# A change to a kernel

A Trainium2 kernel in raw Bass. Each change is traced through the code before it is run; then its result is given, and at the end why.

## The inputs

From the reference program:

~~~python
kernel_name = 'mk_xattn_ffn_d2_seqx_r8_4cc5ed'
~~~

The reference program's inputs, by name, type and shape:

~~~text
x: float32 [32, 128, 128]
ctx_1024: float32 [32, 128, 128]
mask_BxSxS2_ik1: int32 [32, 128, 128]
L0_xattn_Wq: float32 [128, 128]
L0_xattn_Wk: float32 [128, 128]
L0_xattn_Wv: float32 [128, 128]
L0_xattn_Wo: float32 [128, 128]
L0_ffn_W1: float32 [512, 128]
L0_ffn_b1: float32 [512]
L0_ffn_W2: float32 [128, 512]
L0_ffn_b2: float32 [128]
L1_xattn_Wq: float32 [128, 128]
L1_xattn_bq: float32 [128]
L1_xattn_Wk: float32 [32, 128]
L1_xattn_bk: float32 [32]
L1_xattn_Wv: float32 [32, 128]
L1_xattn_bv: float32 [32]
L1_xattn_Wo: float32 [128, 128]
L1_xattn_bo: float32 [128]
L1_xattn_ln_g: float32 [128]
L1_xattn_ln_b: float32 [128]
L1_ffn_wg_red: float32 [16, 128]
L1_ffn_wg: float32 [8, 16]
L1_ffn_w1: float32 [8, 128, 512]
L1_ffn_b1: float32 [8, 512]
L1_ffn_w2: float32 [8, 512, 128]
L1_ffn_b2: float32 [8, 128]
~~~

## The kernel

This version passes the check below. Parts that the changes do not touch are left out, as marked.

~~~python
from contextlib import ExitStack
from functools import partial
import numpy as np
import concourse.bass as bass
from concourse import mybir
ALU = mybir.AluOpType
ACT = mybir.ActivationFunctionType
AX = mybir.AxisListType
F32 = mybir.dt.float32
BF16 = mybir.dt.bfloat16
F16 = mybir.dt.float16
I32 = mybir.dt.int32
B, S, D = 32, 128, 128
HEADS, DK = 16, 8
KV1 = 4
FF = 512
FC = FF // 128
EXPERTS, GATE = 8, 16
# ... lines 19 to 42 left out
RW = 2 * D + 4
SCORE_AT, TOKEN_AT = 2 * D, 2 * D + 1
TOKENS = B * S
BLOCKS = B + EXPERTS - 1
DUMMIES = BLOCKS - B
REGION = TOKENS + 128
TURNS = 3
LAST = B + 6
BIG_ROUND = 12582912.0
def build(nc, a, out):
    ctx = ExitStack()
    with ctx:
        def sb(name, shape, dt=F32):
            return ctx.enter_context(nc.sbuf_tensor(name, shape, dt))
        sems = {}
        def sem(name):
            if name not in sems:
                sems[name] = ctx.enter_context(nc.semaphore(name))
            return sems[name]
        def count(value):
            return max(value, 0) if isinstance(value, int) else value
        SCORE = ctx.enter_context(nc.psum_tensor("score", [128, 2, 512], F32))
        SCORET = ctx.enter_context(nc.psum_tensor("scoreT", [128, 2, 512], F32))
        bank = [SCORE[:, 0, :], SCORE[:, 1, :], SCORET[:, 0, :], SCORET[:, 1, :]]
        bank += [ctx.enter_context(nc.psum_tensor(f"bank{i}", [128, 512], F32)) for i in range(4, 8)]
        PVOUT = bank[4]
        MAXT = bank[7][:, 264:328].bitcast(BF16)
        XNT, VAL = bank[5][:, 0:PAIR], bank[5][:, PAIR:2 * PAIR]
        HEADED = bank[5][:, 0:HEADS * HALF]
        QK = bank[6]
        OUTT, OUTP, OUTX = bank[7][:, 0:128], bank[7][:, 136:264], bank[7][:, 128:264]
        SUMS, FOLD = bank[7][:, 328:330], bank[7][:, 376:512]
        RANKS = bank[4][:, 256:256 + 2 * EXPERTS]
        BASE = bank[6][:, PAIR:PAIR + 2 * EXPERTS]
        XR = sb("XR", [128, B, RW])
        X = XR[:, :, D:2 * D]
        LX = XR[:, :, D - EXPERTS:2 * D]
        LOGITS = XR[:, :, D - EXPERTS:D]
        eye = sb("eye", [128, 128])
        eyeb = sb("eyeb", [128, 128], BF16)
        ones = sb("ones", [128, 128])
        warm = sb("warm", [128, 1])
        negI = sb("negI", [128, 128], BF16)
        upper = sb("upper", [128, 128], BF16)
        cosT = sb("cosT", [128, 128])
        sinT = sb("sinT", [128, 128])
        W0 = sb("W0", [128, 6, 128])
        W1Q = sb("W1Q", [128, 128])
        W1K = sb("W1K", [128, 128])
        W1V = sb("W1V", [128, 32])
        W1X = sb("W1X", [128, EXPERTS + 128])
        W1OT = sb("W1OT", [128, 128])
        W1G = sb("W1G", [128, EXPERTS + 128])
        lnb = sb("lnb", [128, 128])
        bob = sb("bob", [128, 128])
        bias1 = sb("bias1", [128, EXPERTS + 128])
        Wcp = sb("Wcp", [128, EXPERTS])
        Wc = sb("Wc", [128, EXPERTS])
        cols = sb("cols", [128, 8])
        rowsb = sb("rowsb", [128, 3, 128])
# ... lines 103 to 114 stand in the diff
        mask = sb("mask", [128, BODY, 128], BF16)
        swapped = sb("swapped", [128, BODY, 128], BF16)
        xst = sb("xst", [128, B, 6])
        xmv = sb("xmv", [128, B, 2])
        xrs = sb("xrs", [128, B])
        powers = sb("powers", [128, 9])
        xn = sb("xn", [128, 2, 128])
        xnT = sb("xnT", [128, PAIR])
        xsh = sb("xsh", [128, B])
        xsd = sb("xsd", [128, B])
        rotA = [sb(f"rotA{i}", [128, PAIR]) for i in range(2)]
        rotB = [sb(f"rotB{i}", [128, PAIR]) for i in range(2)]
        full = [sb(f"full{i}", [128, PAIR]) for i in range(2)]
        rest = [sb(f"rest{i}", [128, PAIR]) for i in range(2)]
        pieces = [sb(f"pieces{i}", [128, 2 * 3, PAIR], BF16) for i in range(3)]
        stack = [sb(f"stack{i}", [128, HEADS // 2, 2, PAIR], BF16) for i in range(3)]
        Qs = [s[:, :, 0, :] for s in stack]
        Ks = [s[:, :, 1, :] for s in stack]
        Vc = sb("Vc", [128, BODY, HEADS * VCOL])
        negmax = sb("negmax", [128, 2, 2, HEADS // 2])
        negrest = sb("negrest", [128, 2, HEADS // 2])
        negp = sb("negp", [128, 2, DK, HEADS // 2], BF16)
        negpT = [sb(f"negpT{i}", [128, 128], BF16) for i in range(2)]
        P32 = sb("P32", [128, QUARTERS, 512])
        outs = sb("outs", [128, 2, 128])
        rden = sb("rden", [128, HEADS])
        onorm = sb("onorm", [128, 128])
        ostat = sb("ostat", [128, 6])
        omv = sb("omv", [128, BODY, 2])
        orstd = sb("orstd", [128, BODY])
        oT = sb("oT", [128, 128])
        fxn = sb("fxn", [128, 2, 2, 128])
        fstats = sb("fstats", [128, 2, 2, 6])
        fmv = sb("fmv", [128, 2, 2, 2])
        frstd = sb("frstd", [128, 2, 2])
        fxnT = sb("fxnT", [128, 2, PAIR])
# ... lines 151 to 163 stand in the diff
        mstats = sb("mstats", [128, B, 6])
        mmv = sb("mmv", [128, B, 2])
        mrstd = sb("mrstd", [128, B])
        mshift = sb("mshift", [128, B])
        spent = P32[:].rearrange("p c n -> p (c n)")
        past = spent[0:1, 0:2 * BLOCKS * EXPERTS].rearrange("p (i n e) -> p i n e", i=2, e=EXPERTS)
        lg = sb("lg", [128, TURNS, 2, EXPERTS])
        ex = sb("ex", [128, TURNS, 2, EXPERTS])
        cand = sb("cand", [128, 2, EXPERTS])
        product = sb("product", [128, 2, EXPERTS])
        chosen = sb("chosen", [128, TURNS, 2, EXPERTS], F16)
        both = sb("both", [128, EXPERTS], F16)
        sums = sb("sums", [128, TURNS, EXPERTS], F16)
        regions = sb("regions", [128, EXPERTS])
        top = sb("top", [128, 3, B])
        sloti = sb("sloti", [128, B], I32)
        first = sb("first", [128, 3, EXPERTS + 1])
        blank = sb("blank", [128, EXPERTS, RW])
        zero = blank[:, 0, 0:2 * D]
        nothing = blank[:, 0, 0:PAIR // 2].bitcast(BF16)
        blk = sb("blk", [1, BLOCKS])
        steps = sb("steps", [1, EXPERTS])
        place = sb("place", [1, 3, BLOCKS])
        base = sb("base", [1, BLOCKS], I32)
        ends = sb("ends", [1, EXPERTS], I32)
        expert = sb("expert", [1, BLOCKS], I32)
        before = sb("before", [128, 128], F16)
        onesh = sb("onesh", [128, 128], F16)
        rows_d = nc.dram_tensor("expert_rows", [(EXPERTS + 1) * REGION, RW], F32, kind="Internal").ap()
        xd = a["x"].rearrange("b s d -> s b d")
        maskd = a["mask"].rearrange("b q k -> q b k")
        ctxd = a["ctxT"]
        first_loads = [
            (eye[:], a["eye"]), (W0[:], a["W0"].rearrange("n e m -> e n m")), (cosT[:], a["cosT"]), (sinT[:], a["sinT"]),
            (eyeb[:], a["eyeb"]),
        ]
        other_loads = [
            (wgr[:], a["wg"]), (negI[:], a["negI"]), (upper[:], a["upper"]),
            (W1Q[:], a["W1Q"]), (W1K[:], a["W1K"]), (W1V[:], a["W1V"]),
            (W1X[:, EXPERTS:], a["W1O"]), (W1OT[:], a["W1OT"]), (cols[:, 0:5], a["cols"]),
            (rowsb[:, 0, 0:32], a["bv"].partition_broadcast(128)),
            (rowsb[:, 1, :], a["bo"].partition_broadcast(128)),
            (rowsb[:, 2, :], a["b2"].partition_broadcast(128)),
            (F1b[:], a["F1b"]), (WGR[:], a["WGR"]), (rank[:], a["rank"].partition_broadcast(128)),
            (before[:], a["before"]), (blk[:], a["blk"].rearrange("(o n) -> o n", o=1)),
# ... lines 209 to 217 stand in the diff
        FIRST_LOADED, LOADED, EXPERTS_LOADED = 16 * len(first_loads), 16 * (len(other_loads) + len(late_loads)), 16 * len(expert_loads)
        def rows_of(tile, s):
            return tile[s:s + 15 * STRIDE + 1:STRIDE]
        def both_pieces(b, s):
            q, k = QSLOT[s], 3 + KSLOT[s]
            return pieces[b][:, q:k + 1:k - q, :]
        body = {}
        def run(step, t):
            body["i"] = t // BODY
            step(t, t % BODY)
        def run_early(step, p):
            if isinstance(p, int) and p >= PAIRS - EARLY:
                run(step, p - (PAIRS - EARLY) - AHEAD)
        def body_loop(eng, step, first=-AHEAD, before=None, end=B + 3):
            for t in range(first, BODY):
                if before and t in before:
                    before[t]()
                run(step, t)
            with eng.Fori(1, NB) as i:
                body["i"] = i
                for j in range(BODY):
                    step(i * BODY + j, j)
            for t in range(NB * BODY, end):
                if before and t in before:
                    before[t]()
                run(step, t)
        def body_steps(step, first, end, before=None):
            for t in range(first, end):
                if before and t in before:
                    before[t]()
                run(step, t)
        def every_pair(step):
            for p in range(PAIRS):
                step(p, p % 2)
        def pair_loop(eng, step):
            for p in range(2):
                step(p, p)
            with eng.Fori(1, (PAIRS - EARLY) // 2) as i:
                for b in range(2):
                    step(i * 2 + b, b)
            for p in range(PAIRS - EARLY, PAIRS):
                step(p, p % 2)
        def is_batch(t):
            return not isinstance(t, int) or 0 <= t < B
        def is_pair(p):
            return not isinstance(p, int) or 0 <= p < PAIRS
        def pair(k):
            return body["i"] * (BODY // 2) + k // 2
        def turn(k):
            return k // 2 % 3
        def turns(k):
            return body["i"] + k // BODY + 1
        def block_loop(eng, step, first, end):
            body["entered"] = False
            for j in range(first, 2 * TURNS):
                step(j, j % TURNS, j // TURNS + 1)
            body["entered"] = True
            with eng.Fori(1, BLOCKS // TURNS // 2) as i:
                for r in range(2 * TURNS):
                    step(i * (2 * TURNS) + r, r % TURNS, i * 2 + (r // TURNS + 1))
            body["entered"] = True
            for j in range(BLOCKS - TURNS, end):
# ... lines 280 to 282 left out
        def _(sp):
# ... lines 284 to 289 left out
            def attention(L):
                T0, P0 = L * B, L * PAIRS
                n_kv = (HEADS, KV1)[L]
                def known(value):
                    return value if isinstance(value, int) else sp.snap(value)
                def load_ctx(k):
                    p, b = pair(k), turn(k)
                    if is_pair(p):
                        read, column = known(p + P0 - 2), known(p * PAIR)
                        sp.wait_ge(sem("v_projected"), count(read))
                        sp.dma_start(ctxT[b][:], ctxd[:, bass.ds(column, PAIR)]).then_inc(sem(f"ctx_loaded{L}{b}"), 16)
                def load_adj(k):
                    p, b = pair(k), turn(k)
                    if is_pair(p):
                        made, row = known(p - 2), known(p * 2)
                        sp.wait_ge(sem("mask_made"), count(made))
                        sp.dma_start(adj[b][:], maskd[:, bass.ds(row, 2), :]).then_inc(sem(f"adj_loaded{b}"), 16)
                def stack_free(p):
                    read = 4 * P0 if L and isinstance(p, int) and p < 3 else known(4 * (p + P0 - 2))
# ... lines 309 to 314 left out
                def stack_both(k):
                    p, b = pair(k), turn(k)
                    if is_pair(p):
                        high, middle, low = known(p + P0 + 1), known(3 * (p + P0) + 1), known(3 * (p + P0) + 3)
# ... lines 319 to 328 left out
                def swap_mask(k):
                    p, b = pair(k), turn(k)
                    if is_pair(p):
                        slots = slice(k % BODY, k % BODY + 2)
                        sp.wait_ge(sem("mask_made"), known(p + 1))
# ... lines 334 to 369 left out
            sp.dma_start(rows_d[0:DUMMIES * 128, 0:2 * D].rearrange("(n p) w -> p n w", p=128),
                         zero.unsqueeze(1).broadcast_to([128, DUMMIES, 2 * D])).then_inc(sem("rows_blank"), 16)
            sp.dma_start(rows_d[0:DUMMIES * 128, 2 * D:RW], a["tails"][0:DUMMIES * 128]).then_inc(sem("rows_blank"), 16)
            sp.dma_start(blank[:, :, 2 * D:RW], a["tails"][DUMMIES * 128:].rearrange("(e p) w -> p e w", p=128)
# ... lines 374 to 377 left out
            for e in range(EXPERTS // 2):
                row = sp.value_load(ends[0:1, e:e + 1], min_val=0, max_val=(EXPERTS + 1) * REGION - 128)
                sp.dma_start(rows_d[bass.ds(row, 128), :], blank[:, e, :]).then_inc(sem("rows_blank"), 16)
            def first_row(j):
                return sp.value_load(base[0:1, bass.ds(j, 1)], min_val=0, max_val=(EXPERTS + 1) * REGION - 128)
            def load_xn(j, r, row):
                sp.wait_ge(sem("b_transposed"), count(j - TURNS + 1))
                sp.dma_start(XA[r], rows_d[bass.ds(row, 128), 0:D]).then_inc(sem(f"xa_loaded{r}"), 16)
            def load_x(j, r, row):
                sp.wait_ge(sem("b_y_ready"), count(j - TURNS + 1))
                sp.dma_start(XB[r], rows_d[bass.ds(row, 128), D:RW]).then_inc(sem(f"xb_loaded{r}"), 16)
# ... lines 389 to 392 left out
            assert BLOCKS // TURNS % 2 == 1 and BLOCKS % TURNS == 0
            def step(j, r, turn):
                if body["entered"]:
                    rows[(r + 1) % TURNS], rows[(r + 2) % TURNS] = first_row(j + 1), first_row(j + 2)
                    body["entered"] = False
                if not isinstance(j, int) or j + TURNS < BLOCKS:
                    if not isinstance(j, int) or j >= 0:
                        rows[r] = first_row(j + TURNS)
                    load_xn(j + TURNS, r, rows[r])
                if not isinstance(j, int) or 0 <= j + 1 < BLOCKS:
                    load_x(j + 1, (r + 1) % TURNS, rows[(r + 1) % TURNS])
            block_loop(sp, step, -TURNS, BLOCKS)
        @block.tensor
        def _(pe):
# ... lines 407 to 411 left out
            def attention(L):
# ... lines 413 to 427 left out
                def project_q(k, half):
                    p = pair(k)
                    if is_pair(p) and half <= 1 - L:
                        if half == 0:
                            pe.wait_ge(sem("xnT_ready"), p + P0 + 1)
                            if L == 0 and isinstance(p, int) and p == 1:
# ... lines 434 to 442 left out
                def base_logits(k):
                    p = pair(k)
                    if is_pair(p):
                        pe.wait_ge(sem("xnT_ready"), p + P0 + 1)
                        pe.wait_ge(sem("k_full"), p + P0)
                        if not isinstance(p, int) or p == 0:
# ... lines 449 to 452 left out
                def project_k(k, half):
                    p, b = pair(k), turn(k)
                    if is_pair(p) and half <= 1 - L:
                        if half == 0:
                            pe.wait_ge(sem(f"ctx_loaded{L}{b}"), 16 * turns(k))
                            if L == 0 and isinstance(p, int) and p == 0:
# ... lines 459 to 464 left out
                        at = SCORE[:, 0, :] if L == 0 and isinstance(p, int) and p == 0 else QK
# ... lines 466 to 541 left out
                def pairs_before(p):
                    return min(p, PAIRS - 1) if isinstance(p, int) else p
                def headed_seen(t):
                    if not isinstance(t, int) or t >= 0:
# ... lines 546 to 574 left out
                def max_transpose(t):
                    if not isinstance(t, int) or t - 3 <= B:
                        pe.wait_ge(sem("attn_added"), count((t + T0) - 3))
                    if is_batch(t):
                        if L and isinstance(t, int) and t == 0:
# ... lines 580 to 635 left out
            def ffn(early):
# ... lines 637 to 643 left out
                def up(p, b):
                    if is_pair(p):
                        pe.wait_ge(sem("f_xnT_ready"), p + 1)
                        for c in range(FC):
                            if c % 2 == 0:
                                pe.wait_ge(sem("f_relu"), count(FC * (p - 1) + c + 2))
# ... lines 650 to 653 left out
                def down(p, b):
                    pe.wait_ge(sem("f_relu"), FC * (p + 1))
                    for h in range(2):
                        pe.wait_ge(sem("f_added"), count(2 * p + h - 1))
                        for c in range(FC):
                            mm = nc.tensor.matmul(bank[(4, 7)[h]][:, 0:128], hT[:, b, c, h * S:(h + 1) * S], F2[:, c, :],
                                                  start=(c == 0), stop=(c == FC - 1))
# ... lines 661 to 684 left out
            def experts():
                def step(j, r, turn):
                    n1, n2 = (r + 1) % TURNS, (r + 2) % TURNS
                    if not isinstance(j, int) or j + 2 < BLOCKS:
                        pe.wait_ge(sem(f"xa_loaded{n2}"), 16 * (turn + (r + 2) // TURNS))
                        pe.wait_ge(sem("b_xT_ready"), count(j + 2))
                        nc.tensor.transpose(bank[0][:, 0:128], XA[n2], eye[:]).then_inc(sem("b_transposed"), 1)
                    if not isinstance(j, int) or 0 <= j + 1 < BLOCKS:
                        if isinstance(j, int) and j + 2 >= BLOCKS:
                            pe.wait_ge(sem("b_xT_ready"), j + 2)
                        pe.wait_ge(sem("b_picked"), count(j + 2))
                        for c in range(FC):
                            mm = nc.tensor.matmul(bank[1 + n1][:, c * 128:(c + 1) * 128], W1e[n1][:, c * 128:(c + 1) * 128], bxT[n1],
                                                  start=True, stop=True)
                        mm.then_inc(sem("b_up"), 1)
                    if not isinstance(j, int) or 0 <= j < BLOCKS:
                        e = pe.value_load(expert[0:1, bass.ds(j, 1)], min_val=0, max_val=EXPERTS - 1)
                        pe.wait_ge(sem("b_y_ready"), count(j + 1 - TURNS))
                        pe.wait_ge(sem("b_gelu"), count(j + 1))
                        for c in range(FC):
                            mm = nc.tensor.matmul(bank[4 + r][:, 0:D], bhT[r][:, c * 128:(c + 1) * 128],
                                                  M2[:, bass.ds(e, 1), c:c + 1, :].rearrange("p o c n -> p (o c n)"),
                                                  start=(c == 0), stop=(c == FC - 1))
                        mm.then_inc(sem("b_down"), 1)
                pe.wait_ge(sem("experts_loaded"), EXPERTS_LOADED)
                block_loop(pe, step, -2, BLOCKS)
# ... lines 711 to 743 left out
        def _(act):
            act.wait_ge(sem("ones_set"), 1)
            nc.scalar.activation(warm[:], ones[:, 0:1], ACT.Exp).then_inc(sem("warm"), 1)
            def attention(L):
# ... lines 748 to 801 left out
                def normalise(k):
                    p = pair(k)
                    if is_pair(p):
                        if L == 0:
                            group = next(g for g, (_, end) in enumerate(GROUPS) if 2 * p < end) if isinstance(p, int) else len(GROUPS) - 1
# ... lines 807 to 810 left out
                        for i in range(2):
                            x = X[:, 2 * p + i, :] if isinstance(p, int) else X[:, bass.ds(p * 2 + i, 1), :].rearrange("p o d -> p (o d)")
                            at = slice(2 * p + i, 2 * p + i + 1) if isinstance(p, int) else bass.ds(p * 2 + i, 1)
                            nc.scalar.activation(xn[:, i, :], x, ACT.Identity, bias=xsh[:, at], scale=xrs[:, at]
                                                 ).then_inc(sem("xn_ready"), 1)
                def normalise_out(k):
                    u, b = pair(k), turn(k)
                    if is_pair(u):
                        act.wait_ge(sem("m_shifted"), u + 1)
                        act.wait_ge(sem("logits_centred"), u + 1)
                        for i in range(2):
                            at = slice(2 * u + i, 2 * u + i + 1) if isinstance(u, int) else bass.ds(u * 2 + i, 1)
                            nc.scalar.activation(ex[:, b, i, :], lg[:, b, i, :], ACT.Exp, scale=mrstd[:, at]).then_inc(sem("gate_exp"), 1)
                        for i in range(2):
                            if isinstance(u, int):
                                y, x, at = XR[:, 2 * u + i, 0:D], X[:, 2 * u + i, :], slice(2 * u + i, 2 * u + i + 1)
                            else:
                                at = bass.ds(u * 2 + i, 1)
                                y = XR[:, at, 0:D].rearrange("p o d -> p (o d)")
# ... lines 830 to 855 left out
            def ffn(early):
# ... lines 857 to 861 left out
                def relus(p, b):
                    if is_pair(p):
                        for c in range(FC):
# ... lines 865 to 880 left out
            def experts():
                def step(j, r, turn):
                    n1, n2 = (r + 1) % TURNS, (r + 2) % TURNS
                    if not isinstance(j, int) or j + 2 < BLOCKS:
                        act.wait_ge(sem("b_transposed"), count(j + 3))
                        nc.scalar.copy(bxT[n2], bank[0][:, 0:128]).then_inc(sem("b_xT_ready"), 1)
                    if not isinstance(j, int) or 0 <= j + 1 < BLOCKS:
                        act.wait_ge(sem("b_up"), count(j + 2))
                        for c in range(FC):
                            ins = nc.scalar.activation(bhT[n1][:, c * 128:(c + 1) * 128], bank[1 + n1][:, c * 128:(c + 1) * 128],
                                                       ACT.Gelu, bias=b1e[n1][:, c:c + 1])
                        ins.then_inc(sem("b_gelu"), 1)
                nc.scalar.activation(warm[:], ones[:, 0:1], ACT.Gelu).then_inc(sem("warm"), 1)
                block_loop(act, step, -2, BLOCKS)
# ... lines 895 to 907 left out
            for e in range(EXPERTS // 2, EXPERTS):
                row = act.value_load(ends[0:1, e:e + 1], min_val=0, max_val=(EXPERTS + 1) * REGION - 128)
                nc.scalar.dma_start(rows_d[bass.ds(row, 128), :], blank[:, e, :]).then_inc(sem("rows_blank"), 16)
            experts()
        @block.gpsimd
        def _(pool):
# ... lines 914 to 922 left out
            def rstd_of(name, index, n, mv_, rs_, depth=1):
                pool.wait_ge(sem(name + "_stats"), count(2 * n * (index + 1)))
                pool.wait_ge(sem(name), count(n * (index + 1 - depth)))
                nc.gpsimd.tensor_tensor(rs_, mv_[:, :, 1:2].rearrange("p n o -> p (n o)"), powers[:, 5:5 + n], ALU.add).then_inc(sem(name + "_rstd"), 1)
                pool.wait_ge(sem(name + "_rstd"), 2 * index + 1)
                nc.gpsimd.tensor_tensor(rs_, rs_, powers[:, 0:n], ALU.pow).then_inc(sem(name + "_rstd"), 1)
            def x_shift(name, tiles, n, index):
                nc.gpsimd.tensor_tensor(xsd[:, tiles], xmv[:, tiles, 1], powers[:, 5:6].broadcast_to([128, n]), ALU.add
# ... lines 931 to 935 left out
                nc.gpsimd.tensor_tensor(xsh[:, tiles], xmv[:, tiles, 0], xrs[:, tiles], ALU.mult).then_inc(sem(name + "_rstd"), 1)
                pool.wait_ge(sem(name + "_rstd"), 3 * index + 3)
                nc.gpsimd.tensor_tensor(xsh[:, tiles], zero[:, 0:n], xsh[:, tiles], ALU.subtract).then_inc(sem(name), 2)
            def x_deviation(tiles, index):
                pool.wait_ge(sem("shifted1_rstd"), 3 * index + 2)
                nc.gpsimd.tensor_tensor(xsd[:, tiles], xsd[:, tiles], xrs[:, tiles], ALU.mult).then_inc(sem("x_deviated"), 2)
# ... lines 942 to 945 left out
            def attention(L):
                T0, P0 = L * B, L * PAIRS
                def by_vector(p, which):
                    return L == 0 and which == 1 and isinstance(p, int) and p == 0
                def whole(k, which):
                    p = pair(k)
                    if is_pair(p) and not by_vector(p, which):
# ... lines 953 to 955 left out
                        nc.gpsimd.tensor_tensor(full[which][:], rotA[which][:], rotB[which][:], ALU.add).then_inc(sem(f"{nm}_full"), 1)
# ... lines 957 to 967 left out
                def split_max(t, k):
                    if is_batch(t):
# ... lines 970 to 972 left out
                        nc.gpsimd.tensor_tensor(negp[:, :, 0, :], nm, zero[:, 0:HEADS].rearrange("p (r h) -> p r h", r=2), ALU.add).then_inc(sem("negmax_split"), 1)
# ... lines 974 to 978 left out
                def out_rstd(u):
                    if is_pair(u):
# ... lines 981 to 983 left out
                        nc.gpsimd.tensor_tensor(orstd[:, tiles], omv[:, tiles, 1], powers[:, 5:7], ALU.add).then_inc(sem("out_rstd"), 1)
                        pool.wait_ge(sem("out_rstd"), 2 * u + 1)
                        nc.gpsimd.tensor_tensor(orstd[:, tiles], orstd[:, tiles], powers[:, 0:2], ALU.pow).then_inc(sem("out_rstd"), 1)
                def add_bias(k):
                    p = pair(k)
                    if is_pair(p):
# ... lines 990 to 992 left out
                        nc.gpsimd.tensor_tensor(x, x, bias1[:].unsqueeze(1).broadcast_to([128, 2, EXPERTS + 128]), ALU.add
                                                ).then_inc(sem("x_biased"), 1)
                def mean_rstd(u):
                    if is_pair(u):
# ... lines 997 to 999 left out
                        nc.gpsimd.tensor_tensor(rs, mmv[:, tiles, 1], powers[:, 5:7], ALU.add).then_inc(sem("m_rstd"), 1)
# ... lines 1001 to 1004 left out
                def scatter(t):
                    if is_batch(t):
# ... lines 1007 to 1009 left out
                        nc.gpsimd.indirect_dma_start(out=rows_d, out_offset=bass.IndirectOffsetOnAxis(ap=sloti[:, t:t + 1], axis=0),
                                                     in_=XR[:, t, :], in_offset=None).then_inc(sem("scattered"), 16)
                def step(t, j):
# ... lines 1013 to 1015 left out
                    if L == 0:
# ... lines 1017 to 1020 left out
                        if isinstance(t, int) and 1 <= t <= 4:
# ... lines 1022 to 1045 left out
            def ffn_bias(p):
                if is_pair(p):
                    pool.wait_ge(sem("f_xn_ready"), 2 * p + 2)
                    x = X[:, 2 * p:2 * p + 2, :] if isinstance(p, int) else X[:, bass.ds(p * 2, 2), :]
                    nc.gpsimd.tensor_tensor(x, x, rowsb[:, 2:3, :].broadcast_to([128, 2, 128]), ALU.add).then_inc(sem("f_biased"), 1)
# ... lines 1051 to 1072 left out
            def step(j, r, turn):
                pool.wait_ge(sem("b_y_ready"), count(j + 1))
                pool.sem_inc(sem("going_out"), 1)
                at_ = by[r].bitcast(I32)[:, D:D + 1]
                nc.gpsimd.indirect_dma_start(out=out, out_offset=bass.IndirectOffsetOnAxis(ap=at_, axis=0),
                                             in_=by[r][:, 0:D], in_offset=None).then_inc(sem(f"gone_out{r}"), 16)
            block_loop(pool, step, 0, BLOCKS)
            for r in range(TURNS):
                pool.wait_ge(sem(f"gone_out{r}"), 16 * (BLOCKS // TURNS))
        @block.vector
        def _(dve):
            nc.vector.memset(ones[:], 1.0).then_inc(sem("ones_set"), 1)
            nc.vector.memset(XR[:, :, SCORE_AT:RW], 0.0).then_inc(sem("tails_cleared"), 1)
# ... lines 1086 to 1101 left out
            def norm_apply(name, index, n, src, mv_, rs_, dst):
                dve.wait_ge(sem(name + "_rstd"), count(2 * (index + 1)))
                for i in range(n):
                    nc.vector.tensor_scalar(dst(i), src(i), mv_[:, i, 0:1], rs_[:, i:i + 1], ALU.subtract, ALU.mult
                                            ).then_inc(sem(name), 1)
            def attention(L):
# ... lines 1108 to 1110 left out
                def x_of(p):
                    if isinstance(p, int):
                        return lambda i: X[:, 2 * p + i, :]
                    return lambda i: X[:, bass.ds(p * 2 + i, 1), :].rearrange("p o d -> p (o d)")
                def rotate(k, which):
# ... lines 1116 to 1121 left out
                    first_k = L == 0 and which == 1 and isinstance(p, int) and p == 0
                    at = SCORE[:, 0, :] if first_k else QK
                    for tab, dst, off in ((cosT, rotA, 0), (sinT, rotB, PAIR)):
                        ins = nc.vector.tensor_tensor(
                            dst[which][:].rearrange("p (b s) -> p b s", b=2),
                            at[:, off:off + PAIR].rearrange("p (b s) -> p b s", b=2),
                            tab[:].unsqueeze(1).broadcast_to([128, 2, 128]), ALU.mult)
# ... lines 1129 to 1131 left out
                def cut_first_k():
                    h, f, r = pieces[0][:, 3, :], full[1][:], rest[1][:]
                    dve.wait_ge(sem("k_rotated"), 2)
                    nc.vector.tensor_tensor(f, rotA[1][:], rotB[1][:], ALU.add).then_inc(sem("k_full"), 1)
# ... lines 1136 to 1140 left out
                def values(k):
                    p, j = pair(k), k % BODY
                    if is_pair(p):
# ... lines 1144 to 1149 left out
                        nc.vector.tensor_tensor(v, src, bias, ALU.add).then_inc(sem("v_ready"), 1)
# ... lines 1151 to 1172 left out
                def norm_out(t):
                    if is_batch(t):
                        dve.wait_ge(sem("out_transposed"), count(t + T0))
                        dve.wait_ge(sem(f"out_norm{L}"), NORM * t + 1)
                        nc.vector.tensor_tensor(onorm[:].rearrange("p (h d) -> p h d", d=DK), headed[:, :, 0:DK],
                                                rden[:].unsqueeze(2).broadcast_to([128, HEADS, DK]), ALU.mult).then_inc(sem(f"out_norm{L}"), 1)
# ... lines 1179 to 1186 left out
                def pair_of(t, k):
                    return t // 2 if isinstance(t, int) else pair(k)
                def add_out(t, k):
                    if is_batch(t):
                        dve.wait_ge(sem("out_projected"), t + T0 + 1)
                        if L == 0:
                            x = X[:, t, :] if isinstance(t, int) else X[:, bass.ds(t, 1), :].rearrange("p o d -> p (o d)")
                            nc.vector.tensor_tensor(x, x, OUTP, ALU.add).then_inc(sem("attn_added"), 1)
                        else:
                            dve.wait_ge(sem("x_biased"), pair_of(t, k) + 1)
                            dve.wait_ge(sem("out_rstd"), 2 * (t // 2) + 2)
                            nc.vector.scalar_tensor_tensor(LX[:, t, :], OUTX, orstd[:, k % BODY:k % BODY + 1], LX[:, t, :], ALU.mult, ALU.add
                                                           ).then_inc(sem("attn_added"), 1)
                def base_values(k):
                    p = pair(k)
                    if is_pair(p):
# ... lines 1203 to 1206 left out
                        nc.vector.tensor_tensor(LOGITS[:, tiles, :], BASE.rearrange("p (t e) -> p t e", e=EXPERTS),
                                                xsd[:, tiles].unsqueeze(2).broadcast_to([128, 2, EXPERTS]), ALU.mult).then_inc(sem("base_read"), 1)
# ... lines 1209 to 1214 left out
                def choose(u):
# ... lines 1216 to 1223 left out
                    nc.vector.tensor_tensor(lg[:, r], LOGITS[:, tiles, :], top[:, 0, tiles].unsqueeze(2).broadcast_to(per), ALU.add
# ... lines 1225 to 1227 left out
                    nc.vector.scalar_tensor_tensor(cand[:], lg[:, r], 0.0, ranked, ALU.is_ge, ALU.mult).then_inc(sem("topped"), 1)
# ... lines 1229 to 1233 left out
                def carry(u):
# ... lines 1235 to 1238 left out
                    nc.vector.tensor_tensor(both[:], chosen[:, r, 0, :], chosen[:, r, 1, :], ALU.add).then_inc(sem("summed"), 1)
                    dve.wait_ge(sem("summed"), 2 * u + 1)
                    nc.vector.tensor_tensor(sums[:, (u + 1) % TURNS, :], sums[:, r, :], both[:], ALU.add).then_inc(sem("summed"), 1)
                def mean_shift(u):
                    if is_pair(u):
                        tiles = slice(2 * u, 2 * u + 2)
                        dve.wait_ge(sem("m_rstd"), 2 * u + 2)
                        nc.vector.scalar_tensor_tensor(mshift[:, tiles], mmv[:, tiles, 0], -1.0, mrstd[:, tiles], ALU.mult, ALU.mult
                                                       ).then_inc(sem("m_shifted"), 1)
                def place_of(u):
                    if is_pair(u):
                        dve.wait_ge(sem("ranked"), u + 1)
                        nc.vector.tensor_tensor(product[:], RANKS.rearrange("p (t e) -> p t e", e=EXPERTS), chosen[:, u % TURNS],
                                                ALU.mult).then_inc(sem("ranks_read"), 1)
                        dve.wait_ge(sem("ranks_read"), u + 1)
                        with nc.allow_low_precision("row numbers are exact"):
                            nc.vector.tensor_reduce(sloti[:, 2 * u:2 * u + 2], product[:], AX.X, ALU.add).then_inc(sem("slots_ready"), 1)
                def score(u):
                    if is_pair(u):
                        tiles = slice(2 * u, 2 * u + 2)
                        dve.wait_ge(sem("gate_exp"), 2 * u + 2)
                        nc.vector.tensor_reduce(top[:, 2, tiles], ex[:, u % TURNS], AX.X, ALU.add).then_inc(sem("gate_summed"), 1)
                        dve.wait_ge(sem("gate_summed"), u + 1)
                        nc.vector.reciprocal(XR[:, tiles, SCORE_AT], top[:, 2, tiles]).then_inc(sem("scored"), 1)
                def step(t, j):
# ... lines 1264 to 1267 left out
                    if L == 0 and isinstance(t, int) and 0 <= t <= 3:
# ... lines 1269 to 1299 left out
            def ffn(early):
                def x_of(p):
                    if isinstance(p, int):
                        return lambda i: X[:, 2 * p + i, :]
                    return lambda i: X[:, bass.ds(p * 2 + i, 1), :].rearrange("p o d -> p (o d)")
# ... lines 1305 to 1311 left out
                def add(p):
                    dve.wait_ge(sem("f_biased"), p + 1)
                    for h in range(2):
                        dve.wait_ge(sem("f_down"), 2 * p + h + 1)
                        x = x_of(p)(h)
                        nc.vector.tensor_tensor(x, x, bank[(4, 7)[h]][:, 0:128], ALU.add).then_inc(sem("f_added"), 1)
                def x_stats(p):
                    dve.wait_ge(sem("f_added"), 2 * p + 2)
                    for t in range(2 * p, 2 * p + 2):
                        nc.vector.bn_stats(xst[:, t, :], X[:, t, :]).then_inc(sem("x1_stats"), 1)
                    dve.wait_ge(sem("x1_stats"), 4 * p + 2)
                    for t in range(2 * p, 2 * p + 2):
                        nc.vector.bn_aggr(xmv[:, t, :], xst[:, t, :]).then_inc(sem("x1_stats"), 1)
                def step(p, b):
                    stats_of(p + 4, b)
                    normalise(p + 3, 1 - b)
                    add(p)
                    x_stats(p)
                    run_early(early, p)
                def begin(p):
                    dve.wait_ge(sem("attn_added"), 2 * p + 2)
                    stats_of(p, p % 2)
                    if p:
                        normalise(p - 1, (p - 1) % 2)
                def rest():
                    dve.wait_ge(sem("attn_added"), B)
                    every_pair(step)
                    dve.wait_ge(sem("f_added"), 2 * PAIRS)
                return begin, rest
            def end_rows():
                dve.wait_ge(sem("counted"), 1)
                nc.vector.tensor_scalar(ends[:], bank[6][0:1, 0:EXPERTS], 0.0, None, ALU.add).then_inc(sem("ends_ready"), 1)
            def table():
                c = bank[6][:, 0:EXPERTS]
                n = first[:, 1, 0:EXPERTS]
                nc.vector.tensor_scalar(n, c, 63.5, 1.0 / 128, ALU.add, ALU.mult).then_inc(sem("placing"), 1)
                dve.wait_ge(sem("placing"), 1)
                nc.vector.tensor_scalar(n, n, BIG_ROUND, None, ALU.add).then_inc(sem("placing"), 1)
                dve.wait_ge(sem("placing"), 2)
                nc.vector.scalar_tensor_tensor(n, n, BIG_ROUND, regions[:], ALU.subtract, ALU.subtract).then_inc(sem("placing"), 1)
                dve.wait_ge(sem("placing"), 3)
                nc.vector.tensor_tensor_scan(first[:, 0, 1:EXPERTS + 1], n, zero[:, 0:EXPERTS], 0.0, ALU.add, ALU.add).then_inc(sem("placing"), 1)
                dve.wait_ge(sem("placing"), 4)
                over = [1, BLOCKS, EXPERTS]
                nc.vector.tensor_tensor(past[:, 0], blk[:].unsqueeze(2).broadcast_to(over),
                                        first[0:1, 0, 1:EXPERTS + 1].unsqueeze(1).broadcast_to(over), ALU.is_ge).then_inc(sem("placing"), 1)
                nc.vector.scalar_tensor_tensor(first[0:1, 2, 0:EXPERTS], rank[0:1, :], float(REGION), zero[0:1, 0:EXPERTS],
                                               ALU.mult, ALU.add).then_inc(sem("placing"), 1)
                dve.wait_ge(sem("placing"), 6)
                nc.vector.scalar_tensor_tensor(first[0:1, 2, 0:EXPERTS], first[0:1, 0, 0:EXPERTS], -128.0, first[0:1, 2, 0:EXPERTS],
                                               ALU.mult, ALU.add).then_inc(sem("placing"), 1)
                nc.vector.tensor_reduce(place[:, 0, :], past[:, 0], AX.X, ALU.add).then_inc(sem("placing"), 1)
                dve.wait_ge(sem("placing"), 8)
                nc.vector.tensor_scalar(expert[:], place[:, 0, :], float(EXPERTS - 1), None, ALU.min).then_inc(sem("placing"), 1)
                nc.vector.tensor_tensor(steps[:], first[0:1, 2, 1:EXPERTS + 1], first[0:1, 2, 0:EXPERTS], ALU.subtract).then_inc(sem("placing"), 1)
                dve.wait_ge(sem("placing"), 10)
                nc.vector.tensor_tensor(past[:, 1], past[:, 0], steps[:].unsqueeze(1).broadcast_to(over), ALU.mult).then_inc(sem("placing"), 1)
                dve.wait_ge(sem("placing"), 11)
                nc.vector.tensor_reduce(place[:, 1, :], past[:, 1], AX.X, ALU.add).then_inc(sem("placing"), 1)
                dve.wait_ge(sem("placing"), 12)
                nc.vector.scalar_tensor_tensor(place[:, 2, :], blk[:], 128.0, place[:, 1, :], ALU.mult, ALU.add).then_inc(sem("placing"), 1)
# ... lines 1373 to 1399 stand in the diff
                dve.wait_ge(sem(f"x_loaded{lo // (B // X_CHUNKS)}"), 16)
                for t in range(lo, end):
                    nc.vector.bn_stats(xst[:, t, :], X[:, t, :]).then_inc(sem("x0_stats"), 1)
                dve.wait_ge(sem("x0_stats"), lo + end)
                for t in range(lo, end):
                    nc.vector.bn_aggr(xmv[:, t, :], xst[:, t, :]).then_inc(sem("x0_stats"), 1)
            step = attention(0)
            def clear(i):
                nc.vector.memset(stack[i][:].bitcast(F32)[:, :, 1, :], ONES).then_inc(sem("stacks_cleared"), 1)
            x_group(0)
            x_group(1)
            for i in range(3):
                clear(i)
            dve.wait_ge(sem("first_loaded"), FIRST_LOADED)
            for t in range(-AHEAD, START):
                run(step, t)
            dve.wait_ge(sem("zeros_set"), 1)
            FW = (F1[:], F2[:].rearrange("p c n -> p (c n)"))
            def sum_weights():
                dve.wait_ge(sem("weights_loaded"), LOADED)
                for i, w in enumerate(FW):
                    nc.vector.tensor_reduce(qred[:, i:i + 1], w, AX.X, ALU.add, apply_absolute_value=True).then_inc(sem("abs_summed"), 1)
            def mean_abs():
                dve.wait_ge(sem("abs_total"), 1)
                nc.vector.tensor_scalar(qgam[:], SUMS, 1.0 / (FF * D), 1e-5, ALU.mult, ALU.add).then_inc(sem("mean_abs"), 1)
                dve.wait_ge(sem("mean_abs"), 1)
                nc.vector.reciprocal(qred[:], qgam[:]).then_inc(sem("mean_abs"), 1)
            def quantize(i):
                w = FW[i]
                dve.wait_ge(sem("mean_abs"), 2)
                nc.vector.tensor_scalar(w, w, qred[:, i:i + 1], 1.0, ALU.mult, ALU.min).then_inc(sem(f"quant{i}"), 1)
                dve.wait_ge(sem(f"quant{i}"), 1)
                nc.vector.tensor_scalar(w, w, -1.0, BIG_ROUND, ALU.max, ALU.add).then_inc(sem(f"quant{i}"), 1)
                dve.wait_ge(sem(f"quant{i}"), 2)
                nc.vector.tensor_scalar(w, w, BIG_ROUND, None, ALU.subtract).then_inc(sem("quantized"), 1)
            def gate_square():
                sum_weights()
                nc.vector.tensor_tensor(wgs[:, 0, :], wgr[:], wgr[:], ALU.mult).then_inc(sem("gate_unit"), 1)
                dve.wait_ge(sem("gate_unit"), 1)
                nc.vector.tensor_reduce(wgn[:, 0:1], wgs[:, 0, :], AX.X, ALU.add).then_inc(sem("gate_unit"), 1)
            def gate_unit():
                dve.wait_ge(sem("gate_unit"), 2)
                dve.wait_ge(sem("gate_norm"), 1)
                nc.vector.tensor_scalar(wgn[:, 2:3], wgn[:, 1:2], 1e-4, None, ALU.max).then_inc(sem("gate_unit"), 1)
                dve.wait_ge(sem("gate_unit"), 3)
                nc.vector.reciprocal(wgn[:, 0:1], wgn[:, 2:3]).then_inc(sem("gate_unit"), 1)
                dve.wait_ge(sem("gate_unit"), 4)
                nc.vector.tensor_scalar(wgs[:, 1, :], wgr[:], wgn[:, 0:1], None, ALU.mult).then_inc(sem("gate_unit"), 1)
                quantize(0)
            def gate_turned():
                dve.wait_ge(sem("gate_T"), 1)
                nc.vector.tensor_copy(wgT[:], FOLD[0:GATE, 0:EXPERTS]).then_inc(sem("gate_unitT"), 1)
                quantize(1)
            def gate_plain():
                dve.wait_ge(sem("gate_joined"), 1)
                nc.vector.tensor_copy(Wcp[:], FOLD[:, 0:EXPERTS]).then_inc(sem("gate_plain"), 1)
                nc.vector.tensor_scalar(lnb[:], ones[:], cols[:, 3:4], None, ALU.mult).then_inc(sem("ln_scaled"), 1)
                nc.vector.tensor_scalar(bob[:], ones[:], cols[:, 4:5], None, ALU.mult).then_inc(sem("ln_scaled"), 1)
            def gate_centred():
                dve.wait_ge(sem("gate_plain"), 1)
                dve.wait_ge(sem("gate_total"), 1)
                nc.vector.scalar_tensor_tensor(Wc[:], FOLD[:, 0:EXPERTS], -1.0 / D, Wcp[:], ALU.mult, ALU.add).then_inc(sem("gate_centred"), 1)
            def scale_norm():
# ... lines 1463 to 1465 left out
                nc.vector.tensor_scalar(W1G[:], W1X[:], cols[:, 2:3], None, ALU.mult).then_inc(sem("ln_scaled"), 1)
                begin(0)
            def fold_bias():
                dve.wait_ge(sem("ln_summed"), 1)
                nc.vector.tensor_tensor(bias1[:, EXPERTS:], FOLD[:, EXPERTS:], rowsb[:, 1, :], ALU.add).then_inc(sem("ln_folded"), 1)
                nc.vector.tensor_copy(bias1[:, 0:EXPERTS], FOLD[:, 0:EXPERTS]).then_inc(sem("ln_folded"), 1)
                begin(1)
            def fold_norm():
                dve.wait_ge(sem("ln_summed"), 2)
                nc.vector.scalar_tensor_tensor(W1X[:], FOLD, -1.0 / D, W1G[:], ALU.mult, ALU.add).then_inc(sem("ln_folded"), 1)
                begin(2)
            def regions_set():
                begin(3)
                nc.vector.tensor_scalar(regions[:], rank[:], float(REGION // 128), None, ALU.mult).then_inc(sem("regions_set"), 1)
                nc.vector.tensor_scalar(sums[:, 0, :], rank[:], float(REGION // 128), None, ALU.mult).then_inc(sem("regions_set"), 1)
# ... lines 1481 to 1511 left out
def kernel(**inputs):
# ... lines 1513 to 1518 left out
    wk1 = np.zeros((16, HEADS // 2, D), np.float32)
# ... lines 1520 to 1532 left out
    arrays = {
        "x": g["x"], "ctxT": g["ctx_1024"].reshape(B * S, D).T, "mask": g["mask_BxSxS2_ik1"],
# ... lines 1535 to 1539 left out
        "W1Q": g["L1_xattn_Wq"][order].T, "W1K": wk1.reshape(128, D).T, "W1V": g["L1_xattn_Wv"].T, "W1O": g["L1_xattn_Wo"].T[packed],
        "W1OT": g["L1_xattn_Wo"][:, packed],
        "cols": cols, "bv": g["L1_xattn_bv"], "bo": g["L1_xattn_bo"], "b2": g["L0_ffn_b2"],
        "F1": g["L0_ffn_W1"].T, "F1b": g["L0_ffn_b1"].reshape(FC, 128).T, "F2": g["L0_ffn_W2"].T,
        "WGR": g["L1_ffn_wg_red"], "wg": g["L1_ffn_wg"],
        "rank": (EXPERTS - np.arange(EXPERTS)).astype(np.float32),
        "M1": g["L1_ffn_w1"], "M1b": g["L1_ffn_b1"].reshape(EXPERTS, FC, 128).transpose(2, 0, 1), "M2": g["L1_ffn_w2"], "M2b": g["L1_ffn_b2"],
    }
    blanks = (DUMMIES + EXPERTS) * 128
    tails = np.zeros((blanks, RW - 2 * D), np.float32)
    tails[:, TOKEN_AT - 2 * D] = (TOKENS + np.arange(blanks, dtype=np.int32)).view(np.float32)
    arrays["tails"] = tails
    arrays["before"] = np.triu(np.ones((128, 128)), 1).astype(np.float16)
    arrays["blk"] = np.arange(BLOCKS, dtype=np.float32)
# ... lines 1554 to 1559 left out
    out = nc.dram_tensor("out_0", (TOKENS + (DUMMIES + EXPERTS) * 128, D), F32, kind="ExternalOutput").ap()
    build(nc, aps, out)
    r = run_bass_kernel_spmd(nc, [feeds], core_ids=[0])
    return r.results[0]["out_0"][0:TOKENS].reshape(B, S, D)
~~~

## The check

Each version is built for the chip and then run in the instruction-level simulator with its race detector on. The run must end, and the outputs must be finite and agree with the reference within bounds. A version can fail by a data race, a semaphore race, a deadlock, NaN or inf, wrong values, a read of memory that it has not written, or a refusal by the build. The simulator fills memory that was never written with NaN and refuses most reads of bytes that still belong to an earlier tile. The race detector takes semaphore waits and drains, with what follows from them, as order. Queue order serves between TensorE's matmuls and transposes, except in the row-tile case below; on another engine it does not order a compute instruction's write after an earlier compute instruction's read, whatever the distance. It also counts as data races, when nothing orders them, two engines on one PSUM bank and 32-partition quadrant, reads included; two matmuls from different row tiles of one tiling mode into one bank and quadrant; and two Pool instructions in which different Q7 cores both read or both write the same 16 partitions, the cores being counted from each operand's start partition. A wait on an engine's compute instruction covers its earlier compute instructions. Most reads of SBUF or PSUM bytes last written under another tensor's name are refused, padding included.

## Change 1, to the kernel above

~~~diff
--- before.py
+++ after.py
@@ -103,12 +103,10 @@
         F1 = sb("F1", [128, FF])
         F1b = sb("F1b", [128, FC])
         F2 = sb("F2", [128, FC, 128])
-        M1b = sb("M1b", [128, EXPERTS, FC])
         WGR = sb("WGR", [GATE, 128])
         wgr = sb("wgr", [EXPERTS, GATE])
-        M1 = sb("M1", [128, EXPERTS, FF])
+        ME = sb("ME", [128, EXPERTS, FF + FC + D])
         M2 = sb("M2", [128, EXPERTS, FC, 128])
-        M2b = sb("M2b", [128, EXPERTS, 128])
         rank = sb("rank", [128, EXPERTS])
         ctxT = [sb(f"ctxT{i}", [128, PAIR]) for i in range(3)]
         adj = [sb(f"adj{i}", [128, 2, 128], I32) for i in range(3)]
@@ -151,13 +149,13 @@
         hT = sb("hT", [128, 2, FC, PAIR])
         qred = sb("qred", [128, 2])
         qgam = sb("qgam", [128, 2])
-        W1e = [sb(f"W1e{i}", [128, FF])[:] for i in range(TURNS)]
+        We = [sb(f"We{i}", [128, FF + FC + D])[:] for i in range(TURNS)]
+        W1e, b1e, b2e = [w[:, 0:FF] for w in We], [w[:, FF:FF + FC] for w in We], [w[:, FF + FC:] for w in We]
         bhT = [sb(f"bhT{i}", [128, FF])[:] for i in range(TURNS)]
         XA = [sb(f"XA{i}", [128, D])[:] for i in range(TURNS)]
         XB = [sb(f"XB{i}", [128, RW - D])[:] for i in range(TURNS)]
         bxT = [sb(f"bxT{i}", [128, 128])[:] for i in range(TURNS)]
         by = [sb(f"by{i}", [128, D + 1])[:] for i in range(TURNS)]
-        b1e = [sb(f"b1e{i}", [128, FC])[:] for i in range(TURNS)]
         wgT = sb("wgT", [GATE, EXPERTS])
         wgn = sb("wgn", [EXPERTS, 3])
         wgs = sb("wgs", [EXPERTS, 2, GATE])
@@ -209,9 +207,9 @@
         ]
         late_loads = [(F1[:], a["F1"]), (F2[:], a["F2"].rearrange("(c p) n -> p c n", p=128))]
         expert_loads = [
-            (M1b[:], a["M1b"]),
-            (M2b[:].rearrange("p e n -> p (e n)"), a["M2b"].rearrange("e n -> (e n)").partition_broadcast(128)),
-            (M1[:], a["M1"].rearrange("e p n -> p e n")),
+            (ME[:, :, FF:FF + FC], a["M1b"]),
+            (ME[:, :, FF + FC:], a["M2b"].partition_broadcast(128)),
+            (ME[:, :, 0:FF], a["M1"].rearrange("e p n -> p e n")),
             (M2[:], a["M2"].rearrange("e (c p) n -> p e c n", p=128)),
         ]
         X_CHUNKS = 4
@@ -1373,27 +1371,34 @@
                 dve.wait_ge(sem("placing"), 13)
                 nc.vector.tensor_scalar(base[:], place[:, 2, :], float(EXPERTS * REGION), None, ALU.add).then_inc(sem("expert_ready"), 1)
             def experts():
+                known = {}
+                def read_expert(j):
+                    if not isinstance(j, int) or j < BLOCKS:
+                        known["e"] = dve.value_load(expert[0:1, bass.ds(j, 1)], min_val=0, max_val=EXPERTS - 1)
                 def step(j, r, turn):
                     n2 = (r + 2) % TURNS
+                    if body["entered"]:
+                        read_expert(j + 2)
+                        body["entered"] = False
                     if not isinstance(j, int) or 0 <= j + 2 < BLOCKS:
-                        e = dve.value_load(expert[0:1, bass.ds(j + 2, 1)], min_val=0, max_val=EXPERTS - 1)
-                        nc.vector.tensor_copy(b1e[n2], M1b[:, bass.ds(e, 1), :].rearrange("p o c -> p (o c)")).then_inc(sem("b_bias"), 1)
-                        nc.vector.tensor_copy(W1e[n2], M1[:, bass.ds(e, 1), :].rearrange("p o n -> p (o n)")).then_inc(sem("b_picked"), 1)
+                        dve.wait_ge(sem("b_y_ready"), count(j))
+                        nc.vector.tensor_copy(We[n2], ME[:, bass.ds(known["e"], 1), :].rearrange("p o n -> p (o n)")).then_inc(sem("b_picked"), 1)
                     if not isinstance(j, int) or 0 <= j < BLOCKS:
                         dve.wait_ge(sem(f"xb_loaded{r}"), 16 * turn)
                         dve.wait_ge(sem(f"gone_out{r}"), count(16 * (turn - 1)))
                         nc.vector.tensor_copy(by[r].bitcast(I32)[:, D:D + 1], XB[r].bitcast(I32)[:, TOKEN_AT - D:TOKEN_AT - D + 1]
                                               ).then_inc(sem("b_numbered"), 1)
-                        e = dve.value_load(expert[0:1, bass.ds(j, 1)], min_val=0, max_val=EXPERTS - 1)
-                        nc.vector.scalar_tensor_tensor(XB[r][:, 0:D], M2b[:, bass.ds(e, 1), :].rearrange("p o n -> p (o n)"),
-                                                       XB[r][:, SCORE_AT - D:SCORE_AT - D + 1], XB[r][:, 0:D], ALU.mult, ALU.add
-                                                       ).then_inc(sem("b_biased"), 1)
+                        nc.vector.scalar_tensor_tensor(XB[r][:, 0:D], b2e[r], XB[r][:, SCORE_AT - D:SCORE_AT - D + 1],
+                                                       XB[r][:, 0:D], ALU.mult, ALU.add).then_inc(sem("b_biased"), 1)
+                    read_expert(j + 3)
+                    if not isinstance(j, int) or 0 <= j < BLOCKS:
                         dve.wait_ge(sem("b_biased"), count(j + 1))
                         dve.wait_ge(sem("b_down"), count(j + 1))
                         nc.vector.scalar_tensor_tensor(by[r][:, 0:D], bank[4 + r][:, 0:D], XB[r][:, SCORE_AT - D:SCORE_AT - D + 1],
                                                        XB[r][:, 0:D], ALU.mult, ALU.add).then_inc(sem("b_y_ready"), 1)
                 dve.wait_ge(sem("expert_ready"), 1)
                 dve.wait_ge(sem("experts_loaded"), EXPERTS_LOADED)
+                read_expert(0)
                 block_loop(dve, step, -2, BLOCKS)
             def x_group(g):
                 lo, end = GROUPS[g]
~~~

### Trace

**Step 1, inventory.**
- Hunk 1: `M1b`, `M1`, `M2b` become `ME` `[128, 8, 512+4+128]`, 644 columns per expert.
- Hunk 2: `We[0..2]`, 644 columns each. `W1e`, `b1e`, `b2e` are views of it; the separate `W1e` and `b1e` tensors go.
- Hunk 3: three of the four expert loads now land in strided slices of `ME`.
- Hunk 4 (vector `experts`): adds `known`, `read_expert` and the wait `b_y_ready >= count(j)`. One copy replaces two, and increment `b_bias` goes. The bias step reads `b2e[r]` instead of `M2b`. `read_expert(0)` stands before the loop.

**Step 2, space and shapes.** The old tables took 16384 + 128 + 4096 = 20608 bytes per partition; `ME` takes 8·644·4 = 20608. `We` takes 7728 against 6144 + 48 before, a growth of 1536 bytes. The full total cannot be formed from the printed lines. The slices match: columns 512:516 take `[128, 8, 4]`, 516:644 take `[128, 8, 128]` from the broadcast `[8, 128]`, and 0:512 take `[128, 8, 512]`. The three tile all 644 columns, so the wide copy reads no unwritten byte. There are still four loads, so `EXPERTS_LOADED` stays right, and the vector queue waits for it before the loop.

**Step 3, operands.** `ME[:, bass.ds(known["e"], 1), :]` flattened is `[128, 644]` fp32, SBUF to SBUF, matching `We[n2]`. `b2e[r]` is `[128, 128]`, as is `XB[r][:, 0:D]`. Both tensor inputs start at partition 0, so the different-quadrant hazard of the Trainium skill's VectorE page cannot arise. The matmul's `W1e[n1]` slice is contiguous inside its row. These are legal.

**Step 4, expert indices.** `BLOCKS` = 39 and `TURNS` = 3. The prologue covers j = -2..5, the loop i = 1..5 covers 6..35, and the tail covers 36..38.
- j = -2 uses `expert[0]` from `read_expert(0)`, fills slot 0, then reads `expert[1]`.
- j = -1 fills slot 1 with expert 1, then reads index 2; j = 0 fills slot 2.
- On loop entry `entered` is True, so r = 0 emits a fresh read of j+2 in every trip. r = 1..5 use the previous step's j+3.
- In the last trip j = 35 reads index 38, which is in bounds.
- j = 36 re-reads 38 because `entered` was set True again, and fills slot 2. `read_expert(39)` is dropped by `j < BLOCKS`. j = 37 and 38 pick nothing.

There are 39 picks in total, so the `b_picked` waits of TensorE up to 39 can be met. No stale register crosses the loop edge.

**Step 5, can the added wait hang?** At step j it needs j results. Steps 0..j-1 each incremented `b_y_ready` earlier in this same queue. Step 0 waits for 0, step 6 for 6, and step 36 for 36. Each is met by an instruction already issued, whose own `b_down` wait sits before it. No cycle appears.

**Step 6, slot reuse.** Step j overwrites the slot of block j-1.
- Its `W1e` was read by up(j-1), and its `b1e` by gelu(j-1). `b_y_ready >= j` implies y(j-1), which waited on `b_down >= j`; TensorE waited on `b_gelu >= j` before that down, and gelu waited on `b_up`.
- Its `b2e` was read by the bias instruction of step j-1, which `b_biased >= j` covered there.

For j = 6, block 5 in slot 2 is protected this way. Steps -2..0 overwrite nothing still in use.

**Step 7, removed `b_bias`.** The printed scalar `experts` waits on `b_up` only. TensorE issues up(j+1) after `b_picked >= j+2`, and that increment now comes from the very copy that writes `b1e`. The chain from copy to gelu holds, and no printed wait names `b_bias`.

**Step 8, is the vector read of `b2e` ordered after its write?** This read is new: formerly it took `M2b`, which a DMA wrote and `experts_loaded` covered. Now the copy of block j in step j-2 writes it, and the bias instruction of step j reads it on the same engine. In a middle trip, j = 7: the copy is in step 5, and step 6's `b_biased >= 7` waits on an instruction later than that copy, so it is covered. In the tail, j = 38: its copy is in step 36, where `b_biased >= 37` follows it; covered. For j = 1, step 0 waits on `b_biased >= 1`, after the copy of step -1; covered.

**Step 9, the same for j = 0.** The copy into `We[0]` is issued in step -2. The waits up to the bias instruction of step 0 are:
- `b_y_ready` for count(-2), count(-1) and count(0), all zero;
- `xb_loaded0 >= 16`;
- `gone_out0 >= 0`.

Only `xb_loaded0` is a real wait. Its DMA is issued by `load_x(0)`, behind `b_y_ready` for a count of 0, and up to there the sync queue's printed `step` has no wait on `b_picked` or on anything TensorE does after it. `b_biased >= 1` and `b_down >= 1` come after the read. So nothing printed waits for the first copy before `b2e[0]` is read.

**Step 10, does queue order carry it?** Three vector instructions lie between: the copies to slots 1 and 2 and the token copy. The VectorE page says that DRAIN does not make a same-engine read-after-write safe, though one intervening vector op removed the stale read in its measurement. On silicon the value is therefore probably right. The detector takes waits and drains as order, and between compute instructions grants queue order only to TensorE's matmuls and transposes, except in the row-tile case. The `value_load`s between are not waits on the copy. The surrounding code waits on its own vector semaphores even for distant writes, such as `attn_added` in `begin`. Whether the detector credits distance for a read after a write is not settled; taken literally, its rule leaves this pair unordered.

**Step 11, weighing.** Indices, loads, shapes, slot reuse and liveness hold. The one open place is the first trip: `tensor_copy(We[0], ...)` in step -2 against the bias instruction's read of `b2e[0]` in step 0, joined by no semaphore. It is present on every schedule if same-engine order is not counted. The forecast is a data race on `We0`, with a pass as the close alternative, should three intervening instructions be enough.

Verdict before the run: it fails with a data race (chance of passing: 45 in 100).

### Result

The version failed with a data race.

~~~text
RaceCondition: Single-core race (core 0)
READ(We0) without proper synchronization with prior op WRITE(We0) which is DVE instruction #1082, but this READ is only synchronized with DVE instructions through #1081.
Prior Instruction I-12125 : DVE TensorCopy out=[dt.float32@We0_set:[[644, 128], [1, 644]]] in=[dt.float32@ME_set:R[DVE_tmp_12130][[5152, 128], [1, 644]]]  update:S[b_picked]++1
Current Instruction I-12169 : DVE TensorScalarPtr out=[dt.float32@XB0_set:[[132, 128], [1, 128]]] in=[dt.float32@We0_set+516:[[644, 128], [1, 128]], dt.float32@XB0_set+128:[[132, 128], [1, 1]], dt.float32@XB0_set:[[132, 128], [1, 128]]] op0=AluOpType.mult reverse0=False op1=AluOpType.add reverse1=False apply_transpose=False is_tensor_scalar_addr=False is_scalar_tensor_tensor=True is_tensor_tensor_scan=False negate_second_output=False  update:S[b_biased]++1
~~~

## Trying a fix

Step 9 found this. DVE instruction #1082 is its first copy into `We[0]`, incrementing `b_picked`; the `We0+516` read is step 0's `b2e[0]`, synchronized only through #1081. The bias instruction needs `b_picked >= j + 1`, since block j's copy makes that increment.

~~~diff
--- before.py
+++ after.py
@@ -1389,4 +1389,5 @@
                         nc.vector.tensor_copy(by[r].bitcast(I32)[:, D:D + 1], XB[r].bitcast(I32)[:, TOKEN_AT - D:TOKEN_AT - D + 1]
                                               ).then_inc(sem("b_numbered"), 1)
+                        dve.wait_ge(sem("b_picked"), count(j + 1))
                         nc.vector.scalar_tensor_tensor(XB[r][:, 0:D], b2e[r], XB[r][:, SCORE_AT - D:SCORE_AT - D + 1],
                                                        XB[r][:, 0:D], ALU.mult, ALU.add).then_inc(sem("b_biased"), 1)
~~~

The wait names the copy that wrote `b2e[r]`, for every j from 0 to 38. Its count never exceeds 39, and that copy was issued two steps earlier in the same queue, so it cannot hang. Later `b_picked` increments come from the same engine after the counted ones. No memory is added. The remaining risk is a second race that the first one hid, since slot reuse rests on `b_biased` and the long chain behind `b_down`; that chain looks complete. Chance of passing: 91 in 100.

The patched version passed the check.

The run confirms that `b_picked >= count(j + 1)` closes the race and that no second one was hidden; the patched version was not run on a chip. It cures the fault: at j = 0 the wait orders the first copy before the read. For later j, step j-1's `b_biased` wait already did so, so it repeats order there. The change stays whole, and the printed lines show no other place to mend.

## Why change 1 failed

The deciding rule is the check's, and the run's message applies it: waits and drains are order, so this vector read after a vector write needs one, and the three vector instructions between do not replace it. Before the change the bias came from `M2b`, which a DMA wrote and `experts_loaded` covered.

On a chip, harm is unlikely: the VectorE page measured that one intervening vector instruction removes the stale read, and three lie here. The same page says AWS's compiler still wants a semaphore.

The trace in hindsight. The forecast was right. Step 9 decided it, finding that no printed wait reaches the copy into `We[0]` before `b2e[0]` is read.

The recount agrees: 8 + 30 + 1 = 39 picks, growth 7728 - 6192 = 1536 bytes, three instructions between.

Step 10 left open whether the detector credits distance for a vector read after a write. The result settles it: three intervening instructions are not enough. The patched version passes, which bears out in the simulator that indices, loads and slot reuse hold. Steps 7 and 9 rested on printed waits only. Step 7's sentence that the scalar `experts` waits on `b_up` only is not exact: it also waits on `b_transposed`, before its copy into `bxT`. The gelu's own wait is `b_up`, so the chain that step 7 draws holds.

To carry over. When a vector operand moves from a DMA-loaded table to a buffer that the vector engine itself fills, look for a wait between that fill and the read, and check the first trip on its own, where waits from earlier steps do not yet exist.
